# A change to a kernel

A Trainium2 kernel in Tile for eight cores. Each change is traced through the code before it is run; then its result is given, and at the end why.

## The inputs

From the reference program:

~~~python
kernel_name = 'mk_adj_resnorm_d4_adj_r2_aa1e63'
~~~

The reference program's inputs, by name, type and shape, before any split over the cores:

~~~text
x: bfloat16 [2048, 256]
adj: bfloat16 [2048, 2048]
L0_gnn_W: bfloat16 [8, 256, 32]
L0_gnn_b: bfloat16 [8, 32]
L1_gnn_W: bfloat16 [256, 1024]
L1_gnn_a: bfloat16 [4, 512, 1]
L2_gnn_W1: bfloat16 [512, 256]
L2_gnn_b1: bfloat16 [256]
L2_gnn_W2: bfloat16 [512, 256]
L2_gnn_b2: bfloat16 [256]
L3_gnn_W: bfloat16 [256, 256]
~~~

## The kernel

This version passes the check below.

~~~python
from contextlib import contextmanager
import concourse.bass as bass
from concourse import mybir
from concourse.masks import make_identity
BF = mybir.dt.bfloat16
F32 = mybir.dt.float32
ACTF = mybir.ActivationFunctionType
ALU = mybir.AluOpType
ENG = mybir.EngineType
CL = 20.0
LEAD = 2
DVE_TT = (7, 11)
WM = (16, (2, 6), (2, 6), (4, 12))
def input_shard_spec():
    return {"adj": (("core_a", "core_b", "hbm"), None)}
def kernel(tc, ins, outs):
    nc = tc.nc
    out = outs[0]
    groups = [list(range(8))]
    x, adj = ins["x"], ins["adj"]
    W0, b0 = ins["L0_gnn_W"], ins["L0_gnn_b"]
    W1, a1 = ins["L1_gnn_W"], ins["L1_gnn_a"]
    W2a, b2a, W2b, b2b = ins["L2_gnn_W1"], ins["L2_gnn_b1"], ins["L2_gnn_W2"], ins["L2_gnn_b2"]
    W3 = ins["L3_gnn_W"]
    with tc.sbuf_pool(name="sb", bufs=1) as sb, tc.sbuf_pool(name="wk", bufs=2) as wk, \
            tc.psum_pool(name="ps", bufs=1) as ps, \
            tc.manual_schedule(engines={ENG.PE, ENG.DVE, ENG.Activation, ENG.Pool}):
        def bank_a(shape, dt=F32):
            return ps.tile(shape, dt, name="pa", tag="a", bufs=4)
        def bank_t(shape, dt=BF):
            return ps.tile(shape, dt, name="pt", tag="t", bufs=2)
        def bank_y():
            return ps.tile([128, 256], F32, name="py", tag="y", bufs=2)
        a16 = sb.tile([16, 128], BF, name="a16")
        W1_sb = [sb.tile([128, 1024], BF, name=f"W1_sb{k}") for k in range(2)]
        adj_sb = [sb.tile([128, 2, 512], BF, name=f"adj_sb{g}") for g in range(4)]
        x_all = [sb.tile([128, 2, 2, 256], BF, name=f"x_all{g}") for g in range(4)]
        x_own = sb.tile([128, 2, 256], BF, name="x_own")
        W0_sb = [sb.tile([128, 8, 32], BF, name=f"W0_sb{k}") for k in range(2)]
        bias = sb.tile([128, 3, 256], BF, name="bias")
        nc.gpsimd.memset(bias[:], 0.0)
        W2a_sb = sb.tile([128, 4, 256], BF, name="W2a_sb")
        W2b_sb = sb.tile([128, 4, 256], BF, name="W2b_sb")
        W3_sb = sb.tile([128, 2, 256], BF, name="W3_sb")
        adjv = adj[:, :].rearrange("(p b) j -> p b j", b=2)
        xv = x[:, :].rearrange("(r p f) d -> p r f d", r=8, p=128)
        nc.sync.dma_start(out=a16[:], in_=a1[:, :, :].flatten().rearrange("(q d) -> q d", d=128))
        pid = nc.sync.partition_id()
        for g in range(4):
            nc.sync.dma_start(out=adj_sb[g][:], in_=adjv[:, :, g * 512:(g + 1) * 512])
        for g in range(4):
            if g == 2:
                for kc in range(2):
                    nc.sync.dma_start(out=W1_sb[kc][:], in_=W1[kc * 128:(kc + 1) * 128, :])
            if g == 3:
                for kc in range(2):
                    nc.sync.dma_start(out=W0_sb[kc][:], in_=W0[:, kc * 128:(kc + 1) * 128, :].rearrange("h k e -> k h e"))
            nc.sync.dma_start(out=x_all[g][:], in_=xv[:, 2 * g:2 * g + 2])
            if g == 0:
                for n, bsrc in enumerate((b0[:, :].flatten(), b2a[:], b2b[:])):
                    nc.sync.dma_start(out=bias[0:1, n], in_=bsrc.unsqueeze(0))
        nc.sync.dma_start(out=x_own[:], in_=x[bass.ds(pid * 256, 256), :].rearrange("(p f) d -> p f d", f=2))
        nc.scalar.preload_act_table_set("natural_log_exp_and_others")
        ident = sb.tile([128, 128], BF, name="ident")
        make_identity(nc, ident[:])
        junk = sb.tile([128, 512], BF, name="junk")
        nc.vector.memset(junk[:], 0.0)
        ones = sb.tile([128, 128], BF, name="ones")
        nc.vector.memset(ones[:], 1.0)
        eps = sb.tile([128, 1], F32, name="eps")
        nc.vector.memset(eps[:], 1e-5)
        nm256 = sb.tile([128, 128], BF, name="nm256")
        nc.vector.memset(nm256[:], -1.0 / 256)
        one1 = sb.tile([128, 1], F32, name="one1")
        nc.vector.memset(one1[:], 1.0)
        identp = sb.tile([128, 2, 256], BF, name="identp")
        nc.gpsimd.memset(identp[:], 0.0)
        for b in range(2):
            nc.gpsimd.tensor_copy(identp[:, b, b * 128:(b + 1) * 128], ident[:])
        X1 = [sb.tile([128, 142], F32, name=f"X1own{b}") for b in range(2)]
        X1b = [X1[b][:].bitcast(BF) for b in range(2)]
        x1 = [X1b[b][:, 0:256] for b in range(2)]
        E1f = [sb.tile([128, 8, 142], F32, name=f"E1_{b}") for b in range(2)]
        E1 = [E1f[b][:].bitcast(BF) for b in range(2)]
        XH = sb.tile([128, 3, 2, 131], F32, name="XH")
        XHb = XH[:].bitcast(BF)
        EH32 = [None] + [sb.tile([128, 8, 2, 131], F32, name=f"EH{h}") for h in range(1, 4)]
        EH = [None] + [EH32[h][:].bitcast(BF) for h in range(1, 4)]
        nc.gpsimd.memset(XHb[:, :, :, 256:258], 0.0)
        for b in range(2):
            nc.gpsimd.memset(X1[b][:], 0.0)
            nc.gpsimd.memset(X1b[b][:, 256:257], 4.0)
        e2_own = sb.tile([128, 2, 256], BF, name="e2_own")
        e3_own = sb.tile([128, 2, 256], BF, name="e3_own")
        e4_own = sb.tile([128, 2, 256], BF, name="e4_own")
        o_own = sb.tile([128, 2, 256], BF, name="o_own")
        E2 = [sb.tile([128, 8, 256], BF, name=f"E2_{b}") for b in range(2)]
        E3 = [sb.tile([128, 8, 256], BF, name=f"E3_{b}") for b in range(2)]
        E4 = [sb.tile([128, 8, 256], BF, name=f"E4_{b}") for b in range(2)]
        EO = [sb.tile([128, 8, 256], BF, name=f"EO_{b}") for b in range(2)]
        adjT = sb.tile([128, 16, 2, 128], BF, name="adjT")
        eaT = [[sb.tile([128, 4, 256], BF, name=f"eaT{f}_{q}") for q in range(2)] for f in range(2)]
        def warm(n, width=256, early=False):
            pt = bank_y() if early else bank_t([128, 512], F32)
            for _ in range(n):
                nc.tensor.matmul(pt[:, 0:width], lhsT=junk[:, 0:128], rhs=junk[:, 0:width], start=True, stop=True)
        def agg_mm(accs, src, n, c, extra):
            for dc in range(2):
                nc.tensor.matmul(accs[dc][:], lhsT=src[:, dc * 128:(dc + 1) * 128],
                                 rhs=adjT[:, c].rearrange("p a i -> p (a i)"),
                                 start=(n == 0 and not extra), stop=(n == 15))
        def evac_agg(accs):
            res = wk.tile([128, 2, 256], BF, name="aggT0", bufs=1)
            nc.scalar.copy(res[:, 0], accs[0][:])
            nc.vector.tensor_copy(res[:, 1], accs[1][:])
            return res
        def agg_half(accs, E, f, b, first):
            for r in range(8):
                for dc in range(2):
                    nc.tensor.matmul(accs[b][dc][:], lhsT=E[f][:, r, dc * 128:(dc + 1) * 128], rhs=adjT[:, 2 * r + f, b],
                                     start=(first and f == 0 and r == 0), stop=(f == 1 and r == 7))
        def stats(src):
            st = wk.tile([128, 6], F32, name="st", bufs=4)
            mv = wk.tile([128, 2], F32, name="mv", bufs=4)
            nc.vector.bn_stats(st[:], src)
            nc.vector.bn_aggr(mv[:], st[:])
            return mv
        def rsq(mv):
            rs = wk.tile([128, 1], F32, name="rs", bufs=4)
            nc.scalar.activation(rs[:], mv[:, 1:2], ACTF.Abs_reciprocal_sqrt, bias=eps[:])
            return rs
        def ln_apply(dst, src, mv, rs):
            nc.vector.tensor_scalar(dst, src, mv[:, 0:1], rs[:], ALU.subtract, ALU.mult)
        def transpose_own(dst, src, b):
            pt = bank_t([128, 2, 128])
            for dc in range(2):
                nc.tensor.transpose(pt[:, dc], src[:, b, dc * 128:(dc + 1) * 128], ident[:])
            nc.vector.tensor_copy(dst[:, :, b * 128:(b + 1) * 128], pt[:])
        def adj_tr(g):
            pt = bank_t([128, 4, 2, 128])
            for c in range(4):
                r, f = (4 * g + c) // 2, c % 2
                for b in range(2):
                    nc.tensor.transpose(pt[:, c, b], adj_sb[g][:, b, (r % 2) * 256 + f:(r % 2) * 256 + 256:2], ident[:])
            nc.vector.tensor_copy(adjT[:, 4 * g:4 * g + 4], pt[:])
            for f in range(2):
                nc.scalar.activation(eaT[f][g // 2][:, 2 * (g % 2):2 * (g % 2) + 2],
                                     adjT[:, 4 * g + f:4 * g + 4:2].rearrange("p r a i -> p r (a i)"), ACTF.Exp)
        accs = [bank_a([128, 256]) for _ in range(2)]
        def agg0(g):
            for c in range(4 * g, 4 * g + 4):
                agg_mm(accs, x_all[g][:, (c // 2) % 2, c % 2], c, c, False)
        warm(12, early=True)
        for g in range(4):
            adj_tr(g)
            if g < 2:
                warm(2, early=True)
        aT = sb.tile([128, 16], BF, name="aT")
        bT = sb.tile([128, 2], F32, name="bT")
        pt = bank_t([128, 16])
        nc.tensor.transpose(pt[:], a16[:], ident[0:16, 0:16])
        nc.vector.tensor_copy(aT[:], pt[:])
        agg0(0)
        pt = bank_t([128, 2, 128])
        for dc in range(2):
            nc.tensor.transpose(pt[:, dc], bias[:, 0, dc * 128:(dc + 1) * 128], ident[:])
        nc.vector.tensor_copy(bT[:], pt[:, :, 0])
        agg0(1)
        W1T = sb.tile([128, 2, 8, 128], BF, name="W1T")
        for kc in range(2):
            pt = bank_t([128, 8, 128])
            for q in range(8):
                nc.tensor.transpose(pt[:, q], W1_sb[kc][:, q * 128:(q + 1) * 128], ident[:])
            (nc.vector.tensor_copy if kc else nc.scalar.copy)(W1T[:, kc], pt[:])
        pw = bank_a([128, 2, 4, 2])
        pm = bank_t([128, 8], F32)
        Wa = sb.tile([128, 2, 8], BF, name="Wa")
        Wac = sb.tile([128, 2, 8], BF, name="Wac")
        def wa_mm():
            for kc in range(2):
                for h in range(4):
                    for dc in range(2):
                        nc.tensor.matmul(pw[:, kc, h], lhsT=W1T[:, kc, 2 * h + dc],
                                         rhs=aT[:, 4 * h + dc:4 * h + 4:2], start=(dc == 0), stop=(dc == 1))
            nc.vector.tensor_copy(Wa[:].rearrange("p c (s h) -> p c s h", s=2), pw[:].rearrange("p c h s -> p c s h"))
        W0f = [W0_sb[kc][:].rearrange("p h e -> p (h e)") for kc in range(2)]
        W0T = sb.tile([128, 2, 2, 128], BF, name="W0T")
        Wz = sb.tile([128, 2, 8], BF, name="Wz")
        xbT = sb.tile([128, 2, 256], BF, name="xbT")
        agg0(2)
        wa_mm()
        pt = bank_t([128, 2, 2, 128])
        for kc in range(2):
            for dc in range(2):
                nc.tensor.transpose(pt[:, dc, kc], W0f[kc][:, dc * 128:(dc + 1) * 128], ident[:])
        nc.scalar.copy(W0T[:], pt[:])
        for kc in range(2):
            nc.tensor.matmul(pm[:], lhsT=nm256[:], rhs=Wa[:, kc], start=(kc == 0), stop=(kc == 1))
        for kc in range(2):
            nc.vector.tensor_tensor(Wac[:, kc], Wa[:, kc], pm[:], ALU.add)
        agg0(3)
        aggT = evac_agg(accs)
        pz = bank_a([128, 2, 8])
        for kc in range(2):
            for dc in range(2):
                nc.tensor.matmul(pz[:, kc], lhsT=W0T[:, dc, kc], rhs=Wac[:, dc], start=(dc == 0), stop=(dc == 1))
        ptx = bank_t([128, 2, 2, 128])
        for dc in range(2):
            for b in range(2):
                nc.tensor.transpose(ptx[:, dc, b], x_own[:, b, dc * 128:(dc + 1) * 128], ident[:])
        nc.vector.tensor_copy(Wz[:], pz[:])
        for dc in range(2):
            nc.scalar.activation(xbT[:, dc], ptx[:, dc].rearrange("p b i -> p (b i)"), ACTF.Identity, bias=bT[:, dc:dc + 1])
        ys = [bank_y() for _ in range(2)]
        for b in range(2):
            nc.tensor.matmul(ys[b][:], lhsT=ident[:], rhs=x_own[:, b], start=True, stop=False)
            nc.tensor.matmul(ys[b][:], lhsT=ones[:], rhs=bias[:, 0], start=False, stop=False)
            for kc in range(2):
                nc.tensor.matmul(ys[b][:], lhsT=aggT[:, kc, b * 128:(b + 1) * 128], rhs=W0f[kc], start=False, stop=(kc == 1))
        psd = bank_a([128, 2, 8])
        for b in range(2):
            rows = slice(b * 128, (b + 1) * 128)
            for kc in range(2):
                nc.tensor.matmul(psd[:, b], lhsT=aggT[:, kc, rows], rhs=Wz[:, kc], start=(kc == 0), stop=False)
            for dc in range(2):
                nc.tensor.matmul(psd[:, b], lhsT=xbT[:, dc, rows], rhs=Wac[:, dc], start=False, stop=(dc == 1))
        sdc = sb.tile([128, 2, 8], F32, name="sdc")
        sdr = [X1[b][:, 130:138] for b in range(2)]
        vp = [X1[b][:, 138:142] for b in range(2)]
        shl = sb.tile([128, 2, 2, 4], BF, name="shl")
        x1T = sb.tile([128, 2, 256], BF, name="x1T")
        r_bc = sb.tile([128, 4, 256], BF, name="r_bc")
        s_bc = sb.tile([128, 4, 256], F32, name="s_bc")
        dl = sb.tile([128, 8], F32, name="dl")
        dl01 = sb.tile([128, 8], F32, name="dl01")
        nmr = sb.tile([128, 1], F32, name="nmr")
        with tc.collective(replica_groups=groups, shared_outs=[t[:] for t in (*E1f, *EH32[1:])], sems=5) as cc:
            def send(k, dst, src):
                inc = cc.remote_dma_broadcast_einops(dst, src, remote_sem=cc.sems[k], repeat="R p f -> S p R f")
                cc.wait_inc(cc.sems[k], inc, acquire=[dst])
            stt = []
            for b in range(2):
                st = wk.tile([128, 6], F32, name="st", bufs=4)
                mv = wk.tile([128, 2], F32, name="mv", bufs=4)
                nc.vector.bn_stats(st[:], ys[b][:])
                nc.vector.bn_aggr(mv[:], st[:])
                stt.append([mv, wk.tile([128, 1], F32, name="lv", bufs=4), wk.tile([128, 1], F32, name="rs", bufs=4)])
            def rstd(b):
                mv, lv, rs = stt[b]
                nc.scalar.activation(lv[:], mv[:, 1:2], ACTF.Ln, bias=eps[:])
                nc.scalar.activation(rs[:], lv[:], ACTF.Exp, scale=-0.5)
            rstd(0)
            rstd(1)
            def x1_apply(b):
                mv, lv, rs = stt[b]
                if b == 0:
                    nc.vector.tensor_scalar(x1[0], ys[0][:], mv[:, 0:1], rs[:], ALU.subtract, ALU.mult)
                else:
                    nc.scalar.activation(x1[1], ys[1][:], ACTF.Identity, bias=nmr[:], scale=rs[:])
            for b in range(2):
                mv, lv, rs = stt[b]
                nc.vector.tensor_scalar(sdr[b], psd[:, b], rs[:], None, ALU.mult)
                if b == 1:
                    nc.vector.tensor_scalar(nmr[:], mv[:, 0:1], rs[:], -1.0, ALU.mult, ALU.mult)
                nc.vector.tensor_scalar(sdc[:, b], sdr[b], CL, -CL, ALU.min, ALU.max)
                nc.scalar.activation(X1[b][:, 129:130], sdc[:, b, 4:5], ACTF.Exp)
                nc.scalar.activation(vp[b], sdc[:, b, 4:8], ACTF.Exp, scale=0.01)
                x1_apply(b)
                send(b, E1f[b][:], X1[b][:])
            nc.vector.tensor_copy(shl[:, :, 0], sdc[:, :, 0:4])
            nc.vector.tensor_tensor(shl[:, :, 1], sdc[:, :, 0:4], shl[:, :, 0], ALU.subtract)
            warm(8)
            dg = bank_t([128, 2], F32)
            for b in range(2):
                for c in range(16):
                    nc.tensor.matmul(dg[:, b:b + 1], lhsT=adjT[:, c, b], rhs=ones[:, 0:1], start=(c == 0), stop=(c == 15))
            prs = []
            def s_rows(hp):
                pr = bank_a([128, 2, 256])
                for hh in range(2):
                    for b in range(2):
                        for lo in range(2):
                            nc.tensor.matmul(pr[:, hh, b * 128:(b + 1) * 128],
                                             lhsT=shl[:, b, lo, 2 * hp + hh:2 * hp + hh + 1].to_broadcast([128, 128]),
                                             rhs=ident[:], start=(lo == 0), stop=(lo == 1))
                nc.scalar.activation(r_bc[:, 2 * hp:2 * hp + 2], pr[:], ACTF.Exp, scale=0.99)
                return pr
            def head_rows(h):
                for b in range(2):
                    ph = bank_a([128, 256])
                    for dc in range(2):
                        nc.tensor.matmul(ph[:], lhsT=x1T[:, dc, b * 128:(b + 1) * 128],
                                         rhs=W1_sb[dc][:, h * 256:(h + 1) * 256], start=(dc == 0), stop=(dc == 1))
                    nc.scalar.activation(XHb[:, h - 1, b, 0:256], ph[:], ACTF.Copy, scale=vp[b][:, h:h + 1])
                send(1 + h, EH32[h][:].rearrange("p r f c -> p r (f c)"), XH[:, h - 1].rearrange("p f c -> p (f c)"))
            pr = s_rows(0)
            for b in range(2):
                pt = bank_t([128, 2, 128])
                for dc in range(2):
                    nc.tensor.transpose(pt[:, dc], x1[b][:, dc * 128:(dc + 1) * 128], ident[:])
                nc.vector.tensor_copy(x1T[:, :, b * 128:(b + 1) * 128], pt[:])
            for b in range(2):
                nc.vector.tensor_copy(XH[:, :, b, 130:131], sdc[:, b, 5:8].unsqueeze(2))
                nc.vector.tensor_scalar(XHb[:, :, b, 256:257], vp[b][:, 1:4].unsqueeze(2), 4.0, None, ALU.mult)
                nc.scalar.activation(XH[:, :, b, 129:130], sdc[:, b, 5:8].unsqueeze(2), ACTF.Exp, scale=0.99)
            head_rows(1)
            nc.scalar.copy(s_bc[:, 0:2], pr[:])
            y1 = [bank_y() for _ in range(2)]
            y1p = sb.tile([128, 2, 256], F32, name="y1p")
            for b in range(2):
                nc.tensor.matmul(y1[b][:], lhsT=ident[:], rhs=x1[b], start=True, stop=False)
            dinv = sb.tile([128, 2], F32, name="dinv")
            Ps, pos, atts = {}, {}, {}
            def produce(t):
                h, g = t // 4, t % 4
                f, r0 = g // 2, (4 * g) % 8
                if t == 2:
                    nc.vector.tensor_scalar(dl[:], E1f[1][:, :, 134], CL, -CL, ALU.min, ALU.max)
                    nc.vector.tensor_scalar(dl01[:], dl[:], 0.01, None, ALU.mult)
                P = Ps[t] = wk.tile([128, 4, 256], BF, name="P", bufs=8)
                for k in (1, 2, 3, 0):
                    r = r0 + k
                    if k == 1 and t >= 2:
                        tmp = wk.tile([128, 256], F32, name="tmp", bufs=4)
                        if h == 0:
                            nc.scalar.activation(tmp[:], s_bc[:, h], ACTF.Relu, bias=dl[:, r:r + 1])
                            nc.scalar.activation(P[:, k], tmp[:], ACTF.Exp, scale=0.99, bias=dl01[:, r:r + 1])
                        else:
                            nc.scalar.activation(tmp[:], s_bc[:, h], ACTF.Relu, bias=EH32[h][:, r, f, 130:131])
                            nc.scalar.activation(P[:, k], tmp[:], ACTF.Exp, scale=0.99)
                    elif h == 0:
                        nc.vector.tensor_scalar(P[:, k], r_bc[:, h], E1f[f][:, r, 129:130], E1f[f][:, r, 138:139], ALU.mult, ALU.max)
                    else:
                        nc.vector.tensor_scalar(P[:, k], r_bc[:, h], EH32[h][:, r, f, 129:130], 1.0, ALU.mult, ALU.max)
                    if k == 3:
                        nc.vector.tensor_tensor(P[:, 2:4], P[:, 2:4], eaT[f][r0 // 4][:, 2:4], ALU.mult)
                eng = nc.vector if t in DVE_TT else nc.gpsimd
                eng.tensor_tensor(P[:, 0:2], P[:, 0:2], eaT[f][r0 // 4][:, 0:2], ALU.mult)
            def mm_units(units):
                for b in range(2):
                    for t, k in units:
                        att_mm(t, k, b)
            def att_mm(t, k, b):
                h, g = t // 4, t % 4
                f, r0 = g // 2, (4 * g) % 8
                if h not in pos:
                    pos[h] = [bank_a([128, 257]) for _ in range(2)]
                nc.tensor.matmul(pos[h][b][:], lhsT=Ps[t][:, k, b * 128:(b + 1) * 128],
                                 rhs=E1[f][:, r0 + k, 0:257] if h == 0 else EH[h][:, r0 + k, f, 0:257],
                                 start=(g == 0 and k == 2), stop=(g == 3 and k == 1))
            def recip(h, b):
                rz = wk.tile([128, 1], F32, name="rz", bufs=4)
                nc.vector.reciprocal(rz[:], pos[h][b][:, 256:257])
                return rz
            def epilogue(h):
                att = atts[h] = wk.tile([128, 2, 256], BF, name="att")
                for b in range(2):
                    rz = recip(h, b)
                    nc.scalar.activation(att[:, b], pos[h][b][:, 0:256], ACTF.Copy, scale=rz[:])
            def tail_tr():
                att = atts[0]
                attT = atts["T"] = wk.tile([128, 2, 2, 128], BF, name="attT", bufs=1)
                pt = bank_t([128, 2, 2, 128])
                for b in range(2):
                    for dc in range(2):
                        nc.tensor.transpose(pt[:, b, dc], att[:, b, dc * 128:(dc + 1) * 128], ident[:])
                nc.scalar.copy(attT[:], pt[:])
            def tail_mm(h):
                for b in range(2):
                    if h == 0:
                        for dc in range(2):
                            nc.tensor.matmul(y1[b][:], lhsT=atts["T"][:, b, dc], rhs=W1_sb[dc][:, 0:256], start=False, stop=False)
                    else:
                        nc.tensor.matmul(y1[b][:], lhsT=ident[:], rhs=atts[h][:, b], start=False, stop=(h == 2))
            for t in range(16 + LEAD):
                if t == 1:
                    head_rows(2)
                if t == 2:
                    pr = s_rows(1)
                    nc.scalar.copy(s_bc[:, 2:4], pr[:])
                if t == 4:
                    head_rows(3)
                if t < 16:
                    produce(t)
                if t == 5:
                    for wt, src in ((W2a_sb, W2a), (W2b_sb, W2b), (W3_sb, W3)):
                        nc.gpsimd.memset(wt[:, 0, 0:2], 0.0)
                        nc.sync.dma_start(out=wt[:], in_=src[:, :].rearrange("(c k) n -> k c n", k=128))
                    nc.scalar.activation(dinv[:], dg[:], ACTF.Ln, bias=one1[:])
                    nc.scalar.activation(dinv[:], dinv[:], ACTF.Exp, scale=-0.5)
                if t == 15:
                    nc.scalar.preload_act_table_set("abs_reciprocal_sqrt_and_small")
                c = t - LEAD
                if c >= 0:
                    if c == 15:
                        tail_mm(2)
                        mm_units([(15, 2), (15, 3), (14, 0), (14, 1), (15, 0), (15, 1)])
                    else:
                        mm_units([(c, 2), (c, 3)])
                        if c > 0:
                            mm_units([(c - 1, 0), (c - 1, 1)])
                    if c in (4, 8, 12):
                        epilogue(c // 4 - 1)
                    if c == 7:
                        tail_tr()
                    if c == 9:
                        tail_mm(0)
                    if c == 11:
                        tail_mm(1)
        y1f = sb.tile([128, 2, 256], F32, name="y1f")
        mvs, rss = [None] * 2, [None] * 2
        for b in range(2):
            nc.scalar.copy(y1p[:, b], y1[b][:])
        def last_head(b):
            rz = recip(3, b)
            nc.vector.scalar_tensor_tensor(y1f[:, b], pos[3][b][:, 0:256], rz[:], y1p[:, b], ALU.mult, ALU.add)
        def nbias(mv, rs):
            nb = wk.tile([128, 1], F32, name="nb", bufs=4)
            nc.vector.tensor_scalar(nb[:], mv[:, 0:1], rs[:], -1.0, ALU.mult, ALU.mult)
            return nb
        def own_T(dst, src, b):
            pt = bank_t([128, 2, 128])
            for dc in range(2):
                nc.tensor.transpose(pt[:, dc], src[:, b, dc * 128:(dc + 1) * 128], ident[:])
            nc.scalar.copy(dst[:, :, b * 128:(b + 1) * 128], pt[:])
        @contextmanager
        def exchange(Es, own):
            with tc.collective(replica_groups=groups, shared_outs=[o[:] for o in Es], sems=len(Es)) as cc:
                def send(b):
                    inc = cc.remote_dma_broadcast_einops(Es[b][:], own[:, b], remote_sem=cc.sems[b], repeat="R p f -> S p R f")
                    cc.wait_inc(cc.sems[b], inc, acquire=[Es[b][:]])
                yield send
        x2T = sb.tile([128, 2, 256], BF, name="x2T")
        hT = sb.tile([128, 2, 256], BF, name="hT")
        xh = sb.tile([128, 2, 256], F32, name="xh")
        y3 = sb.tile([128, 2, 256], F32, name="y3")
        x3f = sb.tile([128, 2, 256], F32, name="x3f")
        y4 = sb.tile([128, 2, 256], F32, name="y4")
        z4 = sb.tile([128, 2, 256], F32, name="z4")
        with exchange(E2, e2_own) as send:
            warm(WM[0])
            last_head(0)
            mvs[0] = stats(y1f[:, 0])
            rss[0] = rsq(mvs[0])
            last_head(1)
            ln_apply(e2_own[:, 0], y1f[:, 0], mvs[0], rss[0])
            send(0)
            mvs[1] = stats(y1f[:, 1])
            rss[1] = rsq(mvs[1])
            ln_apply(e2_own[:, 1], y1f[:, 1], mvs[1], rss[1])
            send(1)
        def conv(E, own, ownT, W, nb, warms, after):
            accs = [[bank_a([128, 128]) for _ in range(2)] for _ in range(2)]
            ys = [bank_y() for _ in range(2)]
            for b in range(2):
                own_T(ownT, own, b)
            warm(warms[0])
            for b in range(2):
                nc.tensor.matmul(ys[b][:], lhsT=ones[:], rhs=bias[:, nb], start=True, stop=False)
                for dc in range(2):
                    nc.tensor.matmul(ys[b][:], lhsT=ownT[:, dc, b * 128:(b + 1) * 128], rhs=W[:, dc], start=False, stop=False)
            warm(warms[1])
            def fin(b):
                res = wk.tile([128, 2, 128], BF, name="aggT")
                nc.scalar.copy(res[:, 0], accs[b][0][:])
                nc.vector.tensor_copy(res[:, 1], accs[b][1][:])
                for dc in range(2):
                    nc.tensor.matmul(ys[b][:], lhsT=res[:, dc], rhs=W[:, 2 + dc], start=False, stop=(dc == 1))
            for f in range(2):
                for b in range(2):
                    agg_half(accs, E, f, b, True)
                    if f == 1 and b == 1:
                        fin(0)
                        after(0, ys[0])
            fin(1)
            after(1, ys[1])
        with exchange(E3, e3_own) as send:
            def after(b, y):
                nc.vector.tensor_scalar(e3_own[:, b], y[:], 0.0, None, ALU.max)
                send(b)
            conv(E2, e2_own, x2T, W2a_sb, 1, WM[1], after)
        for b in range(2):
            nc.vector.tensor_tensor(xh[:, b], e3_own[:, b], e2_own[:, b], ALU.add)
        with exchange(E4, e4_own) as send:
            def after(b, y):
                nc.vector.scalar_tensor_tensor(y3[:, b], y[:], 0.0, xh[:, b], ALU.max, ALU.add)
                mv = mvs[b] = stats(y3[:, b])
                rs = rss[b] = rsq(mv)
                rd = wk.tile([128, 1], F32, name="rd")
                nc.vector.tensor_tensor(rd[:], rs[:], dinv[:, b:b + 1], ALU.mult)
                ln_apply(e4_own[:, b], y3[:, b], mv, rd)
                send(b)
            conv(E3, e3_own, hT, W2b_sb, 2, WM[2], after)
        for b in range(2):
            ln_apply(x3f[:, b], y3[:, b], mvs[b], rss[b])
        accs = [[bank_a([128, 128]) for _ in range(2)] for _ in range(2)]
        warm(WM[3][0])
        for b in range(2):
            for dc in range(2):
                nc.tensor.matmul(accs[b][dc][:], lhsT=e4_own[:, b, dc * 128:(dc + 1) * 128], rhs=ident[:], start=True, stop=False)
        warm(WM[3][1])
        ov = out[:, :].rearrange("(r p f) d -> p r f d", r=8, p=128)
        with exchange(EO, o_own) as send:
            def last(b):
                res = wk.tile([128, 2, 128], BF, name="aggT")
                nc.scalar.copy(res[:, 0], accs[b][0][:])
                nc.vector.tensor_copy(res[:, 1], accs[b][1][:])
                y = bank_y()
                for dc in range(2):
                    nc.tensor.matmul(y[:], lhsT=res[:, dc], rhs=W3_sb[:, dc], start=(dc == 0), stop=(dc == 1))
                nc.scalar.activation(z4[:, b], y[:], ACTF.Relu, scale=dinv[:, b:b + 1])
                nc.vector.tensor_tensor(y4[:, b], z4[:, b], x3f[:, b], ALU.add)
                mv = stats(y4[:, b])
                ln_apply(o_own[:, b], y4[:, b], mv, rsq(mv))
                send(b)
                nc.sync.dma_start(out=ov[:, :, b], in_=EO[b][:])
            for f in range(2):
                for b in range(2):
                    agg_half(accs, E4, f, b, False)
                    if f == 1 and b == 1:
                        last(0)
            last(1)
~~~

## The check

Each version is built for the chip and then run in the instruction-level simulator with its race detector on. The run must end, and the outputs must be finite and agree with the reference within bounds. A version can fail by a data race, a semaphore race, a deadlock, NaN or inf, wrong values, a read of memory that it has not written, or a refusal by the build. The simulator fills memory that was never written with NaN and refuses most reads of bytes that still belong to an earlier tile. Tile gives a tile its slot at its first write; tiles of one tag take their slots in the order in which the code first writes them, while other ready work may be reordered; a deadlock over slots is found when the kernel is built. The race detector takes semaphore waits and drains, with what follows from them, as order. Queue order serves between TensorE's matmuls and transposes, except in the row-tile case below; on another engine it does not order a compute instruction's write after an earlier compute instruction's read, whatever the distance. It also counts as data races, when nothing orders them, two engines on one PSUM bank and 32-partition quadrant, reads included; two matmuls from different row tiles of one tiling mode into one bank and quadrant; and two Pool instructions in which different Q7 cores both read or both write the same 16 partitions, the cores being counted from each operand's start partition. A wait on an engine's compute instruction covers its earlier compute instructions. Most reads of SBUF or PSUM bytes last written under another tensor's name are refused, padding included.

## Change 1, to the kernel above

~~~diff
--- before.py
+++ after.py
@@ -9,8 +9,8 @@
 ENG = mybir.EngineType
 CL = 20.0
 LEAD = 2
-DVE_TT = (7, 11)
-WM = (16, (2, 6), (2, 6), (4, 12))
+DVE_TT = (15,)
+WM = (15, 5, 14, 14)
 def input_shard_spec():
     return {"adj": (("core_a", "core_b", "hbm"), None)}
 def kernel(tc, ins, outs):
@@ -114,8 +114,8 @@
             nc.scalar.copy(res[:, 0], accs[0][:])
             nc.vector.tensor_copy(res[:, 1], accs[1][:])
             return res
-        def agg_half(accs, E, f, b, first):
-            for r in range(8):
+        def agg_half(accs, E, f, b, first, rows=range(8)):
+            for r in rows:
                 for dc in range(2):
                     nc.tensor.matmul(accs[b][dc][:], lhsT=E[f][:, r, dc * 128:(dc + 1) * 128], rhs=adjT[:, 2 * r + f, b],
                                      start=(first and f == 0 and r == 0), stop=(f == 1 and r == 7))
@@ -125,9 +125,9 @@
             nc.vector.bn_stats(st[:], src)
             nc.vector.bn_aggr(mv[:], st[:])
             return mv
-        def rsq(mv):
+        def rsq(mv, scale=1.0, bias=None):
             rs = wk.tile([128, 1], F32, name="rs", bufs=4)
-            nc.scalar.activation(rs[:], mv[:, 1:2], ACTF.Abs_reciprocal_sqrt, bias=eps[:])
+            nc.scalar.activation(rs[:], mv[:, 1:2], ACTF.Abs_reciprocal_sqrt, scale=scale, bias=eps[:] if bias is None else bias)
             return rs
         def ln_apply(dst, src, mv, rs):
             nc.vector.tensor_scalar(dst, src, mv[:, 0:1], rs[:], ALU.subtract, ALU.mult)
@@ -231,8 +231,8 @@
         x1T = sb.tile([128, 2, 256], BF, name="x1T")
         r_bc = sb.tile([128, 4, 256], BF, name="r_bc")
         s_bc = sb.tile([128, 4, 256], F32, name="s_bc")
-        dl = sb.tile([128, 8], F32, name="dl")
-        dl01 = sb.tile([128, 8], F32, name="dl01")
+        dl = sb.tile([128, 2, 8], F32, name="dl")
+        dl01 = sb.tile([128, 2, 8], F32, name="dl01")
         nmr = sb.tile([128, 1], F32, name="nmr")
         with tc.collective(replica_groups=groups, shared_outs=[t[:] for t in (*E1f, *EH32[1:])], sems=5) as cc:
             def send(k, dst, src):
@@ -269,12 +269,7 @@
                 send(b, E1f[b][:], X1[b][:])
             nc.vector.tensor_copy(shl[:, :, 0], sdc[:, :, 0:4])
             nc.vector.tensor_tensor(shl[:, :, 1], sdc[:, :, 0:4], shl[:, :, 0], ALU.subtract)
-            warm(8)
-            dg = bank_t([128, 2], F32)
-            for b in range(2):
-                for c in range(16):
-                    nc.tensor.matmul(dg[:, b:b + 1], lhsT=adjT[:, c, b], rhs=ones[:, 0:1], start=(c == 0), stop=(c == 15))
-            prs = []
+            warm(16)
             def s_rows(hp):
                 pr = bank_a([128, 2, 256])
                 for hh in range(2):
@@ -309,22 +304,21 @@
             y1p = sb.tile([128, 2, 256], F32, name="y1p")
             for b in range(2):
                 nc.tensor.matmul(y1[b][:], lhsT=ident[:], rhs=x1[b], start=True, stop=False)
-            dinv = sb.tile([128, 2], F32, name="dinv")
             Ps, pos, atts = {}, {}, {}
             def produce(t):
                 h, g = t // 4, t % 4
                 f, r0 = g // 2, (4 * g) % 8
-                if t == 2:
-                    nc.vector.tensor_scalar(dl[:], E1f[1][:, :, 134], CL, -CL, ALU.min, ALU.max)
-                    nc.vector.tensor_scalar(dl01[:], dl[:], 0.01, None, ALU.mult)
+                if t in (0, 2):
+                    nc.vector.tensor_scalar(dl[:, f], E1f[f][:, :, 134], CL, -CL, ALU.min, ALU.max)
+                    nc.vector.tensor_scalar(dl01[:, f], dl[:, f], 0.01, None, ALU.mult)
                 P = Ps[t] = wk.tile([128, 4, 256], BF, name="P", bufs=8)
                 for k in (1, 2, 3, 0):
                     r = r0 + k
-                    if k == 1 and t >= 2:
+                    if k == 1:
                         tmp = wk.tile([128, 256], F32, name="tmp", bufs=4)
                         if h == 0:
-                            nc.scalar.activation(tmp[:], s_bc[:, h], ACTF.Relu, bias=dl[:, r:r + 1])
-                            nc.scalar.activation(P[:, k], tmp[:], ACTF.Exp, scale=0.99, bias=dl01[:, r:r + 1])
+                            nc.scalar.activation(tmp[:], s_bc[:, h], ACTF.Relu, bias=dl[:, f, r:r + 1])
+                            nc.scalar.activation(P[:, k], tmp[:], ACTF.Exp, scale=0.99, bias=dl01[:, f, r:r + 1])
                         else:
                             nc.scalar.activation(tmp[:], s_bc[:, h], ACTF.Relu, bias=EH32[h][:, r, f, 130:131])
                             nc.scalar.activation(P[:, k], tmp[:], ACTF.Exp, scale=0.99)
@@ -373,12 +367,12 @@
                     else:
                         nc.tensor.matmul(y1[b][:], lhsT=ident[:], rhs=atts[h][:, b], start=False, stop=(h == 2))
             for t in range(16 + LEAD):
-                if t == 1:
+                if t == 2:
                     head_rows(2)
-                if t == 2:
+                if t == 4:
                     pr = s_rows(1)
                     nc.scalar.copy(s_bc[:, 2:4], pr[:])
-                if t == 4:
+                if t == 6:
                     head_rows(3)
                 if t < 16:
                     produce(t)
@@ -386,8 +380,6 @@
                     for wt, src in ((W2a_sb, W2a), (W2b_sb, W2b), (W3_sb, W3)):
                         nc.gpsimd.memset(wt[:, 0, 0:2], 0.0)
                         nc.sync.dma_start(out=wt[:], in_=src[:, :].rearrange("(c k) n -> k c n", k=128))
-                    nc.scalar.activation(dinv[:], dg[:], ACTF.Ln, bias=one1[:])
-                    nc.scalar.activation(dinv[:], dinv[:], ACTF.Exp, scale=-0.5)
                 if t == 15:
                     nc.scalar.preload_act_table_set("abs_reciprocal_sqrt_and_small")
                 c = t - LEAD
@@ -399,7 +391,7 @@
                         mm_units([(c, 2), (c, 3)])
                         if c > 0:
                             mm_units([(c - 1, 0), (c - 1, 1)])
-                    if c in (4, 8, 12):
+                    if c in (4, 8, 13):
                         epilogue(c // 4 - 1)
                     if c == 7:
                         tail_tr()
@@ -434,49 +426,62 @@
         hT = sb.tile([128, 2, 256], BF, name="hT")
         xh = sb.tile([128, 2, 256], F32, name="xh")
         y3 = sb.tile([128, 2, 256], F32, name="y3")
-        x3f = sb.tile([128, 2, 256], F32, name="x3f")
+        x3s = sb.tile([128, 2, 256], F32, name="x3s")
         y4 = sb.tile([128, 2, 256], F32, name="y4")
-        z4 = sb.tile([128, 2, 256], F32, name="z4")
         with exchange(E2, e2_own) as send:
             warm(WM[0])
+            dg = bank_t([128, 2], F32)
+            for b in range(2):
+                for c in range(16):
+                    nc.tensor.matmul(dg[:, b:b + 1], lhsT=adjT[:, c, b], rhs=ones[:, 0:1], start=(c == 0), stop=(c == 15))
             last_head(0)
             mvs[0] = stats(y1f[:, 0])
             rss[0] = rsq(mvs[0])
-            last_head(1)
             ln_apply(e2_own[:, 0], y1f[:, 0], mvs[0], rss[0])
             send(0)
+            last_head(1)
             mvs[1] = stats(y1f[:, 1])
             rss[1] = rsq(mvs[1])
             ln_apply(e2_own[:, 1], y1f[:, 1], mvs[1], rss[1])
             send(1)
+        deg1 = sb.tile([128, 2], F32, name="deg1")
+        epsd = sb.tile([128, 2], F32, name="epsd")
+        sqd = sb.tile([128, 2], F32, name="sqd")
+        nc.vector.tensor_scalar(deg1[:], dg[:], 1.0, None, ALU.add)
+        nc.vector.tensor_scalar(epsd[:], deg1[:], 1e-5, None, ALU.mult)
+        nc.scalar.activation(sqd[:], deg1[:], ACTF.Abs_reciprocal_sqrt)
+        nc.vector.tensor_tensor(sqd[:], sqd[:], deg1[:], ALU.mult)
         def conv(E, own, ownT, W, nb, warms, after):
             accs = [[bank_a([128, 128]) for _ in range(2)] for _ in range(2)]
             ys = [bank_y() for _ in range(2)]
             for b in range(2):
                 own_T(ownT, own, b)
-            warm(warms[0])
-            for b in range(2):
-                nc.tensor.matmul(ys[b][:], lhsT=ones[:], rhs=bias[:, nb], start=True, stop=False)
-                for dc in range(2):
-                    nc.tensor.matmul(ys[b][:], lhsT=ownT[:, dc, b * 128:(b + 1) * 128], rhs=W[:, dc], start=False, stop=False)
-            warm(warms[1])
+            warm(warms)
             def fin(b):
                 res = wk.tile([128, 2, 128], BF, name="aggT")
                 nc.scalar.copy(res[:, 0], accs[b][0][:])
                 nc.vector.tensor_copy(res[:, 1], accs[b][1][:])
                 for dc in range(2):
                     nc.tensor.matmul(ys[b][:], lhsT=res[:, dc], rhs=W[:, 2 + dc], start=False, stop=(dc == 1))
-            for f in range(2):
-                for b in range(2):
-                    agg_half(accs, E, f, b, True)
-                    if f == 1 and b == 1:
-                        fin(0)
-                        after(0, ys[0])
+            agg_half(accs, E, 0, 0, True)
+            for b in range(2):
+                nc.tensor.matmul(ys[b][:], lhsT=ones[:], rhs=bias[:, nb], start=True, stop=False)
+                for dc in range(2):
+                    nc.tensor.matmul(ys[b][:], lhsT=ownT[:, dc, b * 128:(b + 1) * 128], rhs=W[:, dc], start=False, stop=False)
+            agg_half(accs, E, 0, 1, True)
+            agg_half(accs, E, 1, 0, True)
+            agg_half(accs, E, 1, 1, True, range(4))
+            fin(0)
+            after(0, ys[0])
+            agg_half(accs, E, 1, 1, True, range(4, 8))
             fin(1)
             after(1, ys[1])
         with exchange(E3, e3_own) as send:
             def after(b, y):
-                nc.vector.tensor_scalar(e3_own[:, b], y[:], 0.0, None, ALU.max)
+                if b == 0:
+                    nc.scalar.activation(e3_own[:, b], y[:], ACTF.Relu)
+                else:
+                    nc.vector.tensor_scalar(e3_own[:, b], y[:], 0.0, None, ALU.max)
                 send(b)
             conv(E2, e2_own, x2T, W2a_sb, 1, WM[1], after)
         for b in range(2):
@@ -485,20 +490,18 @@
             def after(b, y):
                 nc.vector.scalar_tensor_tensor(y3[:, b], y[:], 0.0, xh[:, b], ALU.max, ALU.add)
                 mv = mvs[b] = stats(y3[:, b])
-                rs = rss[b] = rsq(mv)
-                rd = wk.tile([128, 1], F32, name="rd")
-                nc.vector.tensor_tensor(rd[:], rs[:], dinv[:, b:b + 1], ALU.mult)
-                ln_apply(e4_own[:, b], y3[:, b], mv, rd)
+                ln_apply(e4_own[:, b], y3[:, b], mv, rsq(mv, scale=deg1[:, b:b + 1], bias=epsd[:, b:b + 1]))
                 send(b)
             conv(E3, e3_own, hT, W2b_sb, 2, WM[2], after)
         for b in range(2):
-            ln_apply(x3f[:, b], y3[:, b], mvs[b], rss[b])
+            rx = wk.tile([128, 1], F32, name="rx")
+            nc.vector.tensor_tensor(rx[:], rsq(mvs[b])[:], sqd[:, b:b + 1], ALU.mult)
+            ln_apply(x3s[:, b], y3[:, b], mvs[b], rx)
         accs = [[bank_a([128, 128]) for _ in range(2)] for _ in range(2)]
-        warm(WM[3][0])
         for b in range(2):
             for dc in range(2):
                 nc.tensor.matmul(accs[b][dc][:], lhsT=e4_own[:, b, dc * 128:(dc + 1) * 128], rhs=ident[:], start=True, stop=False)
-        warm(WM[3][1])
+        warm(WM[3])
         ov = out[:, :].rearrange("(r p f) d -> p r f d", r=8, p=128)
         with exchange(EO, o_own) as send:
             def last(b):
@@ -508,15 +511,15 @@
                 y = bank_y()
                 for dc in range(2):
                     nc.tensor.matmul(y[:], lhsT=res[:, dc], rhs=W3_sb[:, dc], start=(dc == 0), stop=(dc == 1))
-                nc.scalar.activation(z4[:, b], y[:], ACTF.Relu, scale=dinv[:, b:b + 1])
-                nc.vector.tensor_tensor(y4[:, b], z4[:, b], x3f[:, b], ALU.add)
+                nc.vector.scalar_tensor_tensor(y4[:, b], y[:], 0.0, x3s[:, b], ALU.max, ALU.add)
                 mv = stats(y4[:, b])
-                ln_apply(o_own[:, b], y4[:, b], mv, rsq(mv))
+                ln_apply(o_own[:, b], y4[:, b], mv, rsq(mv, bias=epsd[:, b:b + 1]))
                 send(b)
                 nc.sync.dma_start(out=ov[:, :, b], in_=EO[b][:])
-            for f in range(2):
-                for b in range(2):
-                    agg_half(accs, E4, f, b, False)
-                    if f == 1 and b == 1:
-                        last(0)
+            agg_half(accs, E4, 0, 0, False)
+            agg_half(accs, E4, 0, 1, False)
+            agg_half(accs, E4, 1, 0, False)
+            agg_half(accs, E4, 1, 1, False, range(4))
+            last(0)
+            agg_half(accs, E4, 1, 1, False, range(4, 8))
             last(1)
~~~

### Trace

1. Diff in order.
 - `DVE_TT`, `WM` become new constants (`WM` all ints).
 - `agg_half` gains `rows`; `rsq` gains `scale`, `bias`.
 - `dl`, `dl01` grow to [128,2,8].
 - The early `dg` (tag t) goes; `warm(8)` becomes `warm(16)`; `dinv` goes.
 - `produce` fills `dl[:, f]` at t 0 and 2, and k=1 is always on ScalarE.
 - `head_rows(2)` moves to t=2, `s_rows(1)` to t=4, `head_rows(3)` to t=6 (tag a).
 - `epilogue(2)` moves to c=13.
 - `dg` is rebuilt in the E2 exchange; `send(0)` precedes `last_head(1)`; `deg1`, `epsd`, `sqd` are new.
 - `conv` reorders its matmuls and splits the last half; e3 block 0 uses ScalarE Relu.
 - e4 scaling, `x3s` and the last layer use the degree algebraically.

2. Constants. `conv` now does `warm(warms)` with `WM[1]`=5 and `WM[2]`=14; `warm(WM[0])` gets 15 and `warm(WM[3])` 14. No tuple indexing of `WM` entries remains. `x3f`, `z4`, `dinv` and `prs` have no remaining reader; `one1` is only written. Names close.

3. `dl`: who writes before ScalarE reads? t=0: g=0, f=0, so `dl[:,0]` comes from `E1f[0][:, :, 134]`, which is `sdr` column 4 (130+4) delivered by `send(0)`. t=1: g=1, f=0, r0=4, reads `dl[:,0,5]`, written. t=2: f=1 writes `dl[:,1]`; t=3 reads it with r=5. The 8-element halves are disjoint. `s_bc[:,0:2]` is copied before the loop. All bytes have a writer.

4. Are the k=1 values the same? The old form is max(exp(0.99s)·exp(d), exp(0.01d)); the new is exp(0.99·relu(s+d)+0.01d) = max(exp(0.99s+d), exp(0.01d)). Equal, with d clipped to ±20 as `X1[b][:, 129:130]` was.

5. Can ScalarE now block a send that a peer needs? Its t=0 Relu waits for VectorE, which waits for every core's `send(0)`. Both x1 sends and `head_rows(1)` are coded before the loop, on every core alike. `send(3)` at t=2 needs only `E1f` arrivals first, `send(4)` at t=6 only EH1 besides. EH2 is first read at t=8 and EH3 at t=12. No cycle.

6. `s_rows(1)` at t=4 fills `r_bc[:,2:4]` and `s_bc[:,2:4]`; the first reader is h=2 at t=8. In time.

7. Tag a, four slots. t=2: `pr` of `s_rows(0)` is released, `head_rows(2)` uses two, then c=0 takes two for `pos[0]`. t=4: `pos[0]` two plus `pr` one. t=6: `pos[0]` two plus `ph` two, freed by ScalarE's Copy; then c=4 writes `pos[1]` into those two, before (3,0),(3,1) close `pos[0]` and `epilogue(0)` frees it. Would strict rotation break this? In rotation, `pos[0]` 0,1, `pr` 2, `ph` 3 and then 0, still held. But the starting kernel under rotation has `pr` 0, `pos[0]` 1,2, `ph` 3,0, `pos[1]` 1,2 while `pos[0]` is open, a cycle too, and it builds; so slots come from whatever is free. With that, `ph` takes the two free ones. No deadlock.

8. Later: `pos[2]` at c=8 takes `pos[0]`'s slots. `pos[3]` at c=12 takes `pos[1]`'s, freed at c=8. `pos[2]` closes at c=12 with (11,1) and is read at c=13; 13//4-1=2. `tail_mm(2)` at c=15 reads `atts[2]` afterwards. `att` has two slots: `atts[0]` ended at `tail_tr` c=7. `epilogue(2)` now follows the table preload at t=15, but uses only Copy, which the Trainium skill's ScalarE page gives as filler in every set; the last Exp, `produce(15)`, precedes it.

9. Pool and P. t=7 and 11 go to Pool; t=15 to VectorE, which waits for ScalarE's `P[:,1]`; ScalarE's work there needs no later VectorE output. P(t) is last read at c=t+1, well inside eight slots.

10. New `dg`. The tag t has two slots: the `warm(15)` tile, then `dg`. It stays live until `deg1`, which precedes `conv`'s second `own_T` tile in VectorE order and depends on nothing in `conv`. Column 1's start clears bits of column 0's finished group only; the PSUM page says data stays. `adjT` and `ones` are long written. The tile's single reader is VectorE, behind the matmuls.

11. `send(0)` before `last_head(1)`: the data written is `e2_own[:,0]` alone, complete. The later `ln_apply` writes the other half. `y1p` is copied for both b earlier.

12. `conv`. `accs[0]` starts in `agg_half(…,0,0)`, `accs[1]` in (0,1); each [128,128] tile has its own bank. `ys` starts between, in tag y banks. (1,1) over r 0..3 has no stop; `fin(0)` reads `accs[0]`, closed at r=7 by (1,0). r 4..7 then accumulate into `accs[1]`, and r=7 sets stop before `fin(1)`. All eight r are covered once. ScalarE, VectorE and TensorE touch different banks here or are ordered by data. `y1` slots are freed by the `y1p` copies.

13. ScalarE Relu from `ys[0]` to bf16 SBUF is legal; `xh` reads it on VectorE afterwards as a tracked dependency.

14. Algebra. rsq(deg·var+eps·deg) = rstd/√deg, the old `rd`. `sqd` = deg·deg^-½ = √deg; `x3s` = √deg·x3. The last sum is √deg·y4, since relu(dinv·a)·√deg = relu(a); its variance is deg·var, and bias eps·deg gives the same normalized value. Scale and bias are [128,1] fp32 SBUF pointers, which ScalarE takes. deg+1 is at least 1, so finite.

15. `rs`, four slots: `rsq` results are consumed promptly, `mvs` of E4 live in four `mv` slots with only two more needed after. `scalar_tensor_tensor` has one PSUM input `y`. The E4 tail splits exactly like `conv`, with `accs` opened by the identity matmuls and `first` False.

16. Weighing: no step ends in a fault. The riskiest new access is `head_rows(3)` at t=6 in tag a while `pos[0]` is open, closed by two free slots that `ACTF.Copy, scale=vp[b]` returns before `pos[1]`. The forecast is a pass.

Verdict before the run: it passes the check (chance of passing: 88 in 100).

### Result

The version passed the check.

## Why change 1 passed

A near version read memory that it had not written, or went out of bounds:

~~~text
concourse.bass_interp.WorkerFailure: Worker process crashed during simulation: 1 (exit code 1), 2 (exit code 1), 3 (exit code 1), 4 (exit code 1), 5 (exit code 1), 6 (exit code 1), 7 (exit code 1), 8 (exit code 1)
Worker 1 raised RuntimeError: Attempt to read data for sbuf tensor dl01_399 (id: 71) accessed memory that's uninitialized
(The other workers' errors are in this exception's `raised`, and on stderr.)
~~~

From that version to this one:

~~~diff
--- before.py
+++ after.py
@@ -311,4 +311,5 @@
                 if t in (0, 2):
                     nc.vector.tensor_scalar(dl[:, f], E1f[f][:, :, 134], CL, -CL, ALU.min, ALU.max)
+                    nc.vector.tensor_scalar(dl01[:, f], dl[:, f], 0.01, None, ALU.mult)
                 P = Ps[t] = wk.tile([128, 4, 256], BF, name="P", bufs=8)
                 for k in (1, 2, 3, 0):
@@ -326,6 +327,4 @@
                     else:
                         nc.vector.tensor_scalar(P[:, k], r_bc[:, h], EH32[h][:, r, f, 129:130], 1.0, ALU.mult, ALU.max)
-                    if k == 2 and t in (0, 2):
-                        nc.vector.tensor_scalar(dl01[:, f], dl[:, f], 0.01, None, ALU.mult)
                     if k == 3:
                         nc.vector.tensor_tensor(P[:, 2:4], P[:, 2:4], eaT[f][r0 // 4][:, 2:4], ALU.mult)
~~~

The place most easily broken is `dl01`. The change makes every k=1 unit a ScalarE one, so `produce(0)` and `produce(1)` now read `bias=dl01[:, f, r:r + 1]`, which the starting kernel read only from t=2. In `for k in (1, 2, 3, 0)` the k=1 unit comes first. Here `nc.vector.tensor_scalar(dl01[:, f], dl[:, f], 0.01, None, ALU.mult)` stands before that loop, right behind the write of `dl[:, f]`, at t=0 for f=0 and at t=2 for f=1. So each half has a writer in code order before its first Exp, and Tile makes ScalarE wait for it.

The near version wrote `dl01[:, f]` under `if k == 2 and t in (0, 2)`, after the k=1 Exp of the same trip. At t=0 that Exp reads `dl01[:, 0, 1:2]`, which nothing has written. The printed error, worker 1's, names that tensor: `sbuf tensor dl01_399`, `accessed memory that's uninitialized`; all eight workers crashed. The f=1 half has the same fault at t=2, which the run never reached.

The deciding rule is the check's: most reads of memory never written are refused, and this read of an activation's `bias` is one of them. Dependencies follow the order in which the code writes instructions, so a later write cannot feed an earlier read.

On a chip. No chip run of this version is shown, and a pass in the simulator leaves that open.

The trace in hindsight. The forecast was right. Step 3 decided it: it asked who writes `dl` before ScalarE reads, though its worked indices are all of `dl` and it passes over `dl01` with "All bytes have a writer", which is true because the `dl01` line directly follows the `dl` line. Step 9 holds: at t=15 the product over `P[:, 0:2]` now waits on VectorE for ScalarE's `P[:, 1]`, as at t=7 and 11 before. Step 10 is false in "in VectorE order": `own_T` fills its tile with `nc.tensor.transpose` and reads it with `nc.scalar.copy`, so VectorE never touches that tile. What holds is that `deg1` stands before `conv` in the code and waits for nothing in it, so the slot of `dg` comes free. The result settles the tag a slots of steps 7 and 16, where the trace inferred free-slot choice from the passing kernel.

To carry over. When a change makes an operand needed in earlier loop trips, find its writer before the first such read in code order, following the loop's real order, here k=1 before k=2.
